# A change to a kernel

A Trainium2 kernel in raw Bass. Each change is traced through the code before it is run; then its result is given, and at the end why.

## The inputs

The reference program's inputs, by name, type and shape:

~~~text
x: float32 [8, 256, 128]
ctx_1024: float32 [8, 64, 128]
mask_BxSxS2_bk0: bool [8, 256, 64]
L0_xattn_ln1_g: float32 [128]
L0_xattn_ln1_b: float32 [128]
L0_xattn_ln2_g: float32 [128]
L0_xattn_ln2_b: float32 [128]
L0_xattn_ln3_g: float32 [128]
L0_xattn_ln3_b: float32 [128]
L0_xattn_a1_wq: float32 [128, 128]
L0_xattn_a1_wk: float32 [128, 128]
L0_xattn_a1_wv: float32 [128, 128]
L0_xattn_a1_wo: float32 [128, 128]
L0_xattn_a1_bo: float32 [128]
L0_xattn_a2_wq: float32 [128, 128]
L0_xattn_a2_wk: float32 [128, 128]
L0_xattn_a2_wv: float32 [128, 128]
L0_xattn_a2_wo: float32 [128, 128]
L0_xattn_a2_bo: float32 [128]
L0_xattn_ff_w1: float32 [128, 1024]
L0_xattn_ff_b1: float32 [1024]
L0_xattn_ff_w2: float32 [512, 128]
L0_xattn_ff_b2: float32 [128]
L0_xattn_d_q1: float32 [1]
L0_xattn_d_k1: float32 [1]
L0_xattn_d_v1: float32 [1]
L0_xattn_d_w1: float32 [1]
L0_xattn_d_q2: float32 [1]
L0_xattn_d_k2: float32 [1]
L0_xattn_d_v2: float32 [1]
L0_xattn_d_w2: float32 [1]
L1_xattn_qn_w: float32 [128]
L1_xattn_qn_b: float32 [128]
L1_xattn_cn_w: float32 [128]
L1_xattn_cn_b: float32 [128]
L1_xattn_n2_w: float32 [128]
L1_xattn_n2_b: float32 [128]
L1_xattn_q_w: float32 [128, 128]
L1_xattn_kv_w: float32 [128, 256]
L1_xattn_proj_w: float32 [128, 128]
L1_xattn_proj_b: float32 [128]
L1_xattn_fc1_w: float32 [128, 512]
L1_xattn_fc1_b: float32 [512]
L1_xattn_fc2_w: float32 [512, 128]
L1_xattn_fc2_b: float32 [128]
L2_xattn_W_qkv: float32 [384, 128]
L2_xattn_b_qkv: float32 [384]
L2_xattn_W_o: float32 [128, 128]
L2_xattn_b_o: float32 [128]
L2_xattn_ln_gamma: float32 [128]
L2_xattn_ln_beta: float32 [128]
L3_xattn_sa_wq: float32 [128, 128]
L3_xattn_sa_bq: float32 [128]
L3_xattn_sa_wk: float32 [128, 128]
L3_xattn_sa_bk: float32 [128]
L3_xattn_sa_wv: float32 [128, 128]
L3_xattn_sa_bv: float32 [128]
L3_xattn_sa_wo: float32 [128, 128]
L3_xattn_sa_bo: float32 [128]
L3_xattn_ca_wq: float32 [128, 128]
L3_xattn_ca_bq: float32 [128]
L3_xattn_ca_wk: float32 [128, 128]
L3_xattn_ca_bk: float32 [128]
L3_xattn_ca_wv: float32 [128, 128]
L3_xattn_ca_bv: float32 [128]
L3_xattn_ca_wo: float32 [128, 128]
L3_xattn_ca_bo: float32 [128]
L3_xattn_ln1_g: float32 [128]
L3_xattn_ln1_b: float32 [128]
L3_xattn_ln2_g: float32 [128]
L3_xattn_ln2_b: float32 [128]
L3_xattn_ln3_g: float32 [128]
L3_xattn_ln3_b: float32 [128]
L3_xattn_router_w: float32 [128, 8]
L3_xattn_router_b: float32 [8]
L3_xattn_e_w1: float32 [8, 128, 512]
L3_xattn_e_b1: float32 [8, 512]
L3_xattn_e_w2: float32 [8, 512, 128]
L3_xattn_e_b2: float32 [8, 128]
~~~

## The kernel

This version passes the check below. Parts that the changes do not touch are left out, as marked.

~~~python
from collections import Counter
from contextlib import ExitStack
import numpy as np
import concourse.bass as bass
from concourse import mybir
F32 = mybir.dt.float32
BF16 = mybir.dt.bfloat16
F16 = mybir.dt.float16
U8 = mybir.dt.uint8
I8 = mybir.dt.int8
ALU = mybir.AluOpType
ACT = mybir.ActivationFunctionType
AX = mybir.AxisListType
P = 128
NBATCH = 8
SEQ = 256
CTX = 64
D = 128
H = 16
# ... lines 20 to 29 left out
WEIGHT_SCALE = 64.0
# ... lines 31 to 33 left out
class Attention:
    def __init__(self, name, over_self, norm="pre", bias=True):
        self.name, self.over_self = name, over_self
# ... lines 37 to 41 left out
        self.units = NBATCH * self.per_batch
        self.steps = 2 * self.per_batch
        self.table, n, m, s = {}, 0, 0, 0
        for p in range(self.first, self.last + 1):
            for t in range(self.steps):
                for j, items in enumerate(self.rounds[t % self.per_batch]):
# ... lines 48 to 57 left out
    def batch(self, p, t, kind):
        return 2 * p + (t - self.delay.get(kind, 0)) // self.per_batch + self.ahead[kind]
# ... lines 60 to 64 left out
    def round(self, p, t, j):
        if t < 0:
            p, t = p - 1, t + self.steps
        if j >= len(self.rounds[t % self.per_batch]):
# ... lines 69 to 74 left out
    def rounds_before(self, p, t):
        if t < 0:
            p, t = p - 1, t + self.steps
        if isinstance(p, int):
            return 1 + self.ordinal(max((at[0] for key, at in self.table.items() if key < (p, t, 0)), default=-1))
        t = next(x for x in range(t, self.steps) if self.rounds[x % self.per_batch])
        return self.round(p, t, 0)[0]
# ... lines 82 to 109 left out
class QuantAttention(Attention):
# ... lines 111 to 114 left out
    def shape(self):
        self.heads = UNIT // self.keys
        self.per_batch = 2 * H // self.heads
# ... lines 118 to 156 left out
LAYERS = [
# ... lines 158 to 179 left out
BIASED = 8
HI_BY_VECTOR = 1
STEPS = ["q1", "k1", "v1", "w1", "q2", "k2", "v2", "w2"]
def counts(layer):
# ... lines 184 to 186 left out
                 chunk_turned=NCHUNK, chunk_hT=NCHUNK, up=n, act=n, down=n if layer.experts > 1 else NCHUNK,
                 taken=NCHUNK * layer.experts)
        if layer.norm == "post":
            c["x_scaled"] = NBATCH
        if layer.gated:
            c["gated"] = n
        if layer.experts > 1:
            c.update(hT_part=2 * NCHUNK, u_hi=n // 4, split=n, chain=NCHUNK * layer.chain, routed=NCHUNK * 3, route_exp=NCHUNK * 2, logits=NCHUNK * 3)
        return c
    if isinstance(layer, CrossAttention):
        c = dict(t_done=NBATCH, q_done=NBATCH, g_done=NBATCH, hT_made=NBATCH, q_hi=NBATCH, q_lo=NBATCH, x_added=NBATCH,
                 x_based=NBATCH, scored=2 * layer.HALVES, scored_t=2 * layer.HALVES, context_out=NBATCH,
                 valued=2 * NBATCH, den_ready=NBATCH, context_ready=NBATCH, ctx_done=3, ctx_hi=1, ctx_lo=1,
                 ctx_keyed=1, ctx_keyed_v=1, ctx_valued=2)
        for name in ("maxed", "max_hi", "max_split", "max_turned", "max_landed", "exped"):
            c[name] = layer.HALVES
        if layer.norm != "none":
            for name in ("bn", "stats", "eps_added", "rstd", "z"):
                c[name] = NBATCH
        if layer.norm == "post":
            c["x_scaled"] = NBATCH
        c["shifted"] = NBATCH if layer.norm != "none" else 2
        return c
    if isinstance(layer, SelfAttention):
        n, banks = layer.UNITS, layer.UNITS * layer.banks
        c = dict(scored=banks, maxed=banks, scored_t=banks, exped=banks, max_scaled=n, max_hi=n, max_split=n,
                 max_turned=n, max_landed=n, valued=n, keyed=n, keyed_v=n)
        for name in ("t_done", "qk_done", "v_done", "g_done", "hT_made", "qk_hi", "qk_lo", "v_made", "x_added", "x_based",
                     "bn", "stats", "eps_added", "rstd", "shifted", "z", "x_scaled", "context_out", "den_ready",
                     "context_ready"):
            c[name] = NBATCH
        return c
    n = layer.units
    c = dict(round_done=layer.total[0], round_free=layer.total[0], part=layer.total[1],
# ... lines 221 to 226 stand in the diff
TOTAL, BASE = Counter(), []
for _layer in LAYERS:
    BASE.append(Counter(TOTAL))
    for _name, _count in counts(_layer).items():
        TOTAL[_name] += _count
SEMAPHORES = list(TOTAL)
def following(index):
    return (LAYERS[index + 1], BASE[index + 1]) if index + 1 < len(LAYERS) else None
A1, A2 = LAYERS[0], LAYERS[1]
JOINED = [(A1, A1.last, 0), (A2, -1, 1), (A1, A1.last, 1), (A2, -1, 2), (A1, A1.last, 2), (A2, -1, 3)]
JOINED += [x for t in range(4) for x in ((A1, A1.last, 3 + t), (A2, 0, t))]
LAST_ROUND = (A1.last, 6)
F0 = LAYERS[2]
TAIL = [(A2, 4, 0), (A2, 4, 1), (F0, 0, None), (A2, 4, 2), (F0, 0, 0), (A2, 4, 3), (F0, 0, 1), (A2, 5, 0), (F0, 0, 2),
        (A2, 5, 1), (F0, 0, 3)]
TURN_BEFORE = (4, 3)
A2.early = sum(key[:2] < (0, 3) for key in A2.table)
A1.late = (A1.table[(*LAST_ROUND, 0)][0], A2.early)
assert A1.late[0] == A1.total[0] - 1
F0, X1, F1, X2, SA, CA, MOE = LAYERS[2:]
def run_of(layer, first, last):
    return [(layer, n) for n in range(first, last + 1)]
def chunk_of(layer, c, *others):
    plan = []
    for k in range(layer.tiles):
        plan += [(layer, (c, k))] + [x for at, x in others if at == k]
    return plan + [(layer, (c, "end"))] + [x for at, x in others if at == "end"]
def context_of(layer):
    return [(layer, (name,)) for name in ("keys", "values0", "values1", "last")]
PLAN = [(F0, (0, "end"))] + chunk_of(F0, 1)
PLAN += chunk_of(F0, 2, *zip((0, 1, 2, 3), [(X1, ("norm",)), (X1, ("normed",))] + context_of(X1)[:2]))
PLAN += chunk_of(F0, 3, *zip((0, 1, 2, 2, 3, 3), context_of(X1)[2:] + run_of(X1, -4, -1)))
PLAN += run_of(X1, 0, 17) + [(F1, (0, "turn"))]
# ... lines 260 to 276 left out
LAST_ON_SECOND = _last[1][0]
# ... lines 278 to 281 left out
def live(index, count=NBATCH):
    return not isinstance(index, int) or 0 <= index < count
def wait(eng, sem, value):
    if not isinstance(value, int) or value > 0:
        eng.wait_ge(sem, value)
# ... lines 287 to 293 left out
    after = following(LAYERS.index(L))
# ... lines 295 to 297 left out
def build(nc, ins, out):
    with ExitStack() as ctx:
# ... lines 300 to 303 left out
        X = sb("X", [P, NBATCH, 2, D])
# ... lines 305 to 312 left out
        score_scale = sb("score_scale", [P, 2])
        neg_scale = sb("neg_scale", [P, 2])
        out_scale = sb("out_scale", [P, 2])
        ident = sb("ident", [P, P])
        ident16 = sb("ident16", [P, P], F16)
# ... lines 318 to 369 left out
        neg_raw = sb("neg_raw", [P, 4, H])
        neg_max = sb("neg_max", [P, 4, H])
# ... lines 372 to 405 left out
        TP = [bank("turned0"), bank("turned1")]
        CO = bank("context")
        RD = bank("rounds")
        S = {n: ctx.enter_context(nc.semaphore("s_" + n)) for n in SEMAPHORES}
# ... lines 410 to 433 left out
        RDS = [RD, TP[1]]
# ... lines 435 to 438 left out
        def wait_for_bank(eng, L, kind, x):
            before = ROUND[L.name, kind, x][1]
            if before:
                name, count = evicted(before)
                eng.wait_ge(S[name], count)
# ... lines 444 to 453 left out
        LOADS = {
            "x": [(X[:, 0:2, :, :], x_in[:, 0:2])],
# ... lines 456 to 459 left out
            "x_rest": [(X[:, 2:NBATCH, :, :], x_in[:, 2:NBATCH])],
# ... lines 461 to 479 left out
        def _(sp):
            for name in LOAD_ORDER:
                for dst, src in LOADS[name]:
                    sp.dma_start(dst, src).then_inc(loaded[name], 16)
            index = [L.name for L in LAYERS].index("sa")
            L, B = LAYERS[index], BASE[index]
            for n in range(L.UNITS):
                b, u = n // QUADS, n % QUADS
                src = slice(32 * u, 32 * u + 32)
                if u == 0:
                    sp.wait_ge(S["qk_lo"], B["qk_lo"] + b + 1)
                if n in (0, QUADS):
                    sp.wait_ge(S["scored_t"], B["scored_t"] - (8 if n == 0 else 0))
                if n >= QUADS:
                    sp.wait_ge(S["keyed"], B["keyed"] + n - QUADS + 1)
                    sp.wait_ge(S["keyed_v"], B["keyed_v"] + n - QUADS + 1)
                    sp.wait_ge(stacked[u], STACK * b)
                if n >= 2 * QUADS:
                    sp.wait_ge(S["scored_t"], B["scored_t"] + L.banks * (n - 2 * QUADS + 1))
                for x, part in enumerate((0, 1, 0)):
                    sp.dma_start(KS[32 * x:32 * x + 32, u, :], qk_parts[src, b % 2, 1, part, :]).then_inc(stacked[u], 16)
                for x, part in enumerate((0, 0, 1)):
                    sp.dma_start(QS[32 * x:32 * x + 32, b % 2, u, :], qk_parts[src, b % 2, 0, part, :])\
                      .then_inc(stacked[u], 16)
            out_v = out.rearrange("b (t p) d -> p b t d", p=P)
            with sp.Fori(0, NBATCH // 2) as i:
                for u in range(2):
                    b = 2 * i + u
                    sp.wait_ge(fin["done"], b + 1)
                    sp.dma_start(out_v[:, b, :, :], final[:, u, :, :]).then_inc(fin["stored"], 16)
            sp.wait_ge(fin["stored"], 16 * NBATCH)
        @block.tensor
        def _(pe):
            def quant_scores(L, B, p, t):
                n, u, b = L.steps * p + t, t % L.per_batch, t // L.per_batch % 2
                if not live(n, L.units):
# ... lines 516 to 522 stand in the diff
                tile = P * (u // 4 if L.over_self else u)
                dst = SC[t % 2]
                if L.over_self:
                    group = slice(32 * (u % 4), 32 * (u % 4) + 32)
                    for h in (0, 512):
                        if h:
                            wait(pe, S["exped"], B["exped"] + n - 1)
                        last = pe.matmul(dst[:, h:h + 512], QS[group, b, 0, tile:tile + P], KBD[group, b, h:h + 512],
                                         start=True, stop=True)
                else:
                    for g in range(2):
                        group = slice(64 * g, 64 * g + 64)
                        if g:
                            wait(pe, S["subbed"], B["subbed"] + n - 1)
                        last = pe.matmul(dst[:, 512 * g:512 * g + 512], QS[group, b, 0, tile:tile + P],
                                         KBD[group, b, 0:8 * CTX], start=True, stop=True)
                last.then_inc(S["scored"], 1)
            def quant_turn(L, B, p, t):
                t -= L.lag
                n, ring = L.steps * p + t, t % 4
                if not live(n, L.units):
                    return
                made = "normed" if L.over_self else "rounded"
                wait(pe, S[made], B[made] + n + 1)
                wait(pe, S["landed"], B["landed"] + n - 1)
                dst = TP[t % 2][:, :].bitcast(F16)
# ... lines 549 to 554 stand in the diff
                if not live(n, L.units):
                    return
                wait(pe, S["landed"], B["landed"] + n + 1)
                if u == 0:
                    wait(pe, S["context_out"], B["context_out"] + L.batch(p, t, "M"))
                    if not L.over_self:
                        wait(pe, S["v_cast"], B["v_cast"] + L.batch(p, t, "M") + 1)
                src, at = PT16[:, t % 2, :], P * (u // 4 if L.over_self else u)
                for j in range(2):
                    for g in range(4):
                        c = 256 * g + P * j
                        value = V16[:, b, j, 4 * g + u % 4, :] if L.over_self else VC16[:, b, 2 * g + j, :]
                        last = pe.matmul(CO[32 * g:32 * g + 32, at:at + P], value, src[:, c:c + P],
                                         start=(j == 0 and (u % 4 == 0 or not L.over_self)),
                                         stop=(j == 1 and (u % 4 == 3 or not L.over_self)), skip_group_check=True)
                last.then_inc(S["valued"], 1)
            def query_scores(L, B, n, k):
                if not live(n, L.UNITS):
                    return
                u, b = n % QUADS, n // QUADS
                if k == 0:
                    pe.wait_ge(stacked[u], STACK * (b + 1))
                    pe.wait_ge(S["keyed"], B["keyed"] + n + 1)
                    pe.wait_ge(S["keyed_v"], B["keyed_v"] + n + 1)
                m = L.banks * n + k
                dst = SQ[m % 2]
                wait(pe, S["maxed"], B["maxed"] + max(m - 1, 0))
                keys = KBD[0:96, b % 2, UNIT * u:UNIT * u + UNIT].rearrange("p (g k) -> p g k", g=4)
                i, heads, kn = (0, slice(0, 4), P) if k == 0 else (1, slice(2 * k - 2, 2 * k), SEQ)
                view = dst.rearrange("p (g k) -> p g k", k=kn)
                pe.matmul(view, QS[0:96, b % 2, u, P * i:P * i + P], keys[:, heads, 0:kn], start=True, stop=False,
                          skip_group_check=True)
                pe.matmul(view[:, :, kn - P:kn], ident_b[:, :], causal_b[:, 0, None, :].to_broadcast([P, 512 // kn, P]),
                          start=False, stop=True, skip_group_check=True).then_inc(S["scored"], 1)
            def turn_halves(L, B, n):
# ... lines 590 to 593 left out
                for i in range(2):
                    last = pe.transpose(TP[0][:, :].bitcast(F16)[:, P * i:P * i + P], max_halves[:, n % 2, i, :],
                                        ident16[:, :])
                last.then_inc(S["max_turned"], 1)
            def turn_parts(L, B, n, ring):
# ... lines 599 to 602 left out
                for i in range(2):
                    last = pe.transpose(TP[0][:, :].bitcast(BF16)[:, P * i:P * i + P], max_parts[:, ring, i, :],
                                        ident_b[:, :])
                last.then_inc(S["max_turned"], 1)
            def key_scores(L, B, n, k):
# ... lines 608 to 614 left out
                kt, heads, qn = (0, range(2 * k, 2 * k + 2), SEQ) if k < 2 else (1, range(4), P)
                view = SK[m % 2].rearrange("p (g q) -> p g q", q=qn)
                for i, g in enumerate(heads):
# ... lines 618 to 620 left out
                pe.matmul(view[:, :, 0:P], ident_b[:, :], causal_b[:, 1, None, :].to_broadcast([P, 512 // qn, P]),
# ... lines 622 to 670 left out
            def half_scores(L, B, n):
                if not live(n, L.HALVES):
                    return
                b, a, ring = n // 2, n % 2, n // 2 % 4
# ... lines 675 to 684 left out
                wait(pe, S["maxed"], B["maxed"] + n)
                if L.masked:
                    for x in range(2):
                        pe.matmul(SQ[x].rearrange("p (i g k) -> p i g k", i=2, g=QUADS), ident_b[:, :],
                                  mask_b[:, b, :, None, :].to_broadcast([P, 2, QUADS, CTX]), start=True, stop=False,
                                  skip_group_check=True)
                for i in range(2):
                    for part, (q, k) in enumerate(((0, 0), (0, 1), (1, 0))):
                        for x in range(2):
                            group = slice(32 * (2 * a + x), 32 * (2 * a + x) + 32)
                            last = pe.matmul(SQ[x][:, 256 * i:256 * i + 256], q_parts[group, ring, q, P * i:P * i + P],
# ... lines 696 to 700 left out
            def half_keys(L, B, n):
                if not live(n, L.HALVES):
                    return
                b, a, ring = n // 2, n % 2, n // 2 % 4
# ... lines 705 to 707 left out
                if L.masked:
                    for x in range(2):
                        pe.matmul(SK[x].rearrange("p (j q) -> p j q", j=2), ident_b[:, :],
                                  maskT_b[:, b, None, :].to_broadcast([P, 2, SEQ]), start=True, stop=False,
                                  skip_group_check=True)
                for j in range(2):
                    for part, (q, k) in enumerate(((0, 0), (0, 1), (1, 0))):
                        for x in range(2):
                            group = slice(32 * (2 * a + x), 32 * (2 * a + x) + 32)
                            pe.matmul(SK[x][:, 256 * j:256 * j + 256],
                                      KCTX[group, b, k, 2 * j:2 * j + 2, :].rearrange("p g k -> p (g k)"),
                                      q_parts[group, ring, q, :], start=(not L.masked and j == 0 and part == 0),
# ... lines 720 to 741 left out
            def cross_round(L, B, kind, x):
# ... lines 743 to 746 left out
                if kind == "T":
# ... lines 748 to 751 left out
                    for i in range(2):
                        src = X[:, x, i, :] if L.norm == "none" else z[:, x % 2, i, :]
# ... lines 754 to 807 left out
            def round_of(L, B, p, t, j):
# ... lines 809 to 811 left out
                wait(pe, S["round_free"], B["round_free"] + at[0])
                bank = RD
                items = [x for x in L.rounds[t % L.per_batch][j] if live(L.batch(p, t, x[0][0]))]
# ... lines 815 to 822 left out
                        wait(pe, S["context_out"], B["context_out"] + batch + 1)
                        for i in range(2):
                            last = pe.matmul(dst[:, P * i:P * i + P], context[:, b, P * i:P * i + P], w(L.name + "_o"),
                                             start=True, stop=True)
                    elif kind == "V" and L.over_self:
                        for i in range(2):
                            last = pe.matmul(dst[:, P * i:P * i + P], hT[:, b, P * i:P * i + P], w(L.name + "_v"),
                                             start=True, stop=True)
                    elif kind == "V":
                        last = pe.matmul(dst[:, 0:P], ctxT[:, batch, :, :].rearrange("p a k -> p (a k)"),
                                         w(L.name + "_v"), start=True, stop=True)
                    elif kind[0] == "Q" or L.over_self:
                        weight = by_unit[:, "QK".index(kind[0]), :] if L.name == "a1" else w(f"{L.name}_{kind[0].lower()}")
                        last = pe.matmul(dst, weight, hT[:, b, :], start=True, stop=True)
                    else:
                        last = pe.matmul(dst[:, 0:CTX], w(L.name + "_k"), ctxT[:, batch, 0, :], start=True, stop=True)
                last.then_inc(S["round_done"], 1)
            BANK_READERS = ("exped", "maxed", "subbed", "landed", "max_landed", "context_out", "round_free", "act",
                            "hT_made", "q_lo", "qk_lo", "v_made", "x_added", "ctx_lo", "ctx_valued", "gated", "taken", "chunk_hT", "routed")
            def early_chunk(L, c, k):
                B = BASE[LAYERS.index(L)]
                if k is None:
                    pe.wait_ge(S["round_free"], B["round_free"] - 2)
                    chunk_turn(L, B, c)
                    return
                up(L, B, c, k)
                if k > 0:
                    down(L, B, c, k - 1)
            def quant_step(L, p, t):
                if L is F0:
                    early_chunk(L, p, t)
                    return
                if L is A2 and isinstance(p, int) and (p, t) == TURN_BEFORE:
# ... lines 856 to 861 stand in the diff
                quant_values(L, B, p, t)
                if n_rounds > 1:
                    round_of(L, B, p, t, 1)
            def attention(L, B):
                L.run_quant(pe, quant_step)
            def chunk_turn(L, B, c):
                wait(pe, S["z"], B["z"] + 2 * c + 2)
                if isinstance(c, int) and (L.name, "C", c) in ROUND:
                    wait_for_bank(pe, L, "C", c)
                else:
                    wait(pe, S["chunk_hT"], B["chunk_hT"] + c)
                dst = bank_of(L, "C", c)
                for i in range(4):
                    last = pe.transpose(dst[:, P * i:P * i + P], z[:, i // 2, i % 2, :], ident[:, :])
                last.then_inc(S["chunk_turned"], 1)
            def up(L, B, c, k):
                n = L.tiles * c + k
                dst, h = SC[k % 2], hT[:, :, :].rearrange("p a k -> p (a k)")
                if k == 0:
                    wait(pe, S["chunk_hT"], B["chunk_hT"] + c + 1)
                wait(pe, S["act"], B["act"] + n - 1)
                if L is F1 and c == 0 and k < 2:
                    pe.wait_ge(S["exped" if k else "maxed"], B["exped" if k else "maxed"])
                if L.gated:
                    wait(pe, S["gated"], B["gated"] + n - 1)
                    if isinstance(c, int) and (c, k) in ((0, 0), (0, 1)):
                        pe.wait_ge(S["exped"], B["exped"] + k - 1)
                    pe.matmul(dst[:, 512:1024], ff0_up[:, FF + P * k:FF + P * k + P], h, start=True, stop=True)
                    last = pe.matmul(dst[:, 0:512], ff0_up[:, P * k:P * k + P], h, start=True, stop=True)
                else:
                    last = pe.matmul(dst[:, 0:512], ff1_up[:, P * k:P * k + P], h, start=True, stop=True)
                last.then_inc(S["up"], 1)
            def down(L, B, c, k):
# ... lines 895 to 902 left out
                for i in range(4):
                    last = pe.matmul(TP[0][:, P * i:P * i + P], U[:, k % 2, P * i:P * i + P], weight[:, k, :],
# ... lines 905 to 928 left out
            def experts(L, B):
# ... lines 930 to 940 left out
                def down(c, k):
# ... lines 942 to 945 left out
                    if isinstance(c, int) and (c, k) == (0, 4):
                        name, count = evicted(LAST_ON_SECOND)
                        pe.wait_ge(S[name], count)
# ... lines 949 to 952 left out
                    for i in range(4):
                        dst = TP[e % 2][:, P * i:P * i + P]
# ... lines 955 to 994 left out
                def head(c, k):
# ... lines 996 to 1001 left out
                    if k == "first":
                        pe.wait_ge(weights_split, 6 * EXPERTS)
                        pe.wait_ge(S["maxed"], B["maxed"])
                        pe.wait_ge(S["exped"], B["exped"])
                        up(c, 0)
                        up(c, 1)
                for layer, step in HEAD:
                    if layer is L:
                        head(*step)
                    else:
                        plan_step(layer, step)
                chunk(0, True)
                with pe.Fori(1, NCHUNK - 1) as c:
                    chunk(c, True)
                chunk(NCHUNK - 1, False)
            pe.wait_ge(loaded["a"], N_LOADS["a"])
            pe.wait_ge(setup_v, V_SETUP)
            pe.wait_ge(regrouped, 1)
            for i, L in enumerate((A1, A2)):
                if L is A2:
                    pe.wait_ge(loaded["b"], N_LOADS["b"])
                    pe.wait_ge(loaded["ff"], N_LOADS["ff"])
                attention(L, BASE[i])
            for s in BANK_READERS:
                if s != "chunk_hT":
                    wait(pe, S[s], BASE[2][s])
            for L, step in PLAN:
                plan_step(L, step)
            experts(MOE, BASE[-1])
        @block.scalar
        def _(act):
            def quant_exps(L, B, p, t):
                n, ring = L.steps * p + t, t % 4
                if not live(n, L.units):
# ... lines 1036 to 1043 stand in the diff
                                          bias=neg_max[:, ring, h:h + 1], scale=scale,
                                          accum_out=row_sum[:, ring, h:h + 1])
                    if h == (1 if L.over_self else BIASED - 1):
                        last.then_inc(S["exped_half"], 1)
                if not L.over_self:
                    act.wait_ge(S["subbed"], B["subbed"] + n + 1)
                    rest = E[:, ring, CTX * BIASED:]
                    last = act.activation(rest, rest, ACT.Exp, scale=scale)
                last.then_inc(S["exped"], 1)
            def land_halves(L, B, n):
                if not live(n, L.UNITS):
                    return
                act.wait_ge(S["max_turned"], B["max_turned"] + n + 1)
                wait(act, S["scored_t"], B["scored_t"] + L.banks * (n - 2 * QUADS + 1))
                act.activation(QS[96:P, n // QUADS % 2, n % QUADS, :], TP[0][96:P, :].bitcast(F16)[:, 0:SEQ], ACT.Copy)\
                   .then_inc(S["max_landed"], 1)
            def exps(L, B, n, k):
                if not live(n, L.UNITS):
                    return
                m = L.banks * n + k
                act.wait_ge(S["scored_t"], B["scored_t"] + m + 1)
                if k == 0:
                    wait(act, S["valued"], B["valued"] + n - 1)
                act.activation(PT[:, n % 2, 512 * k:512 * k + 512], SK[m % 2], ACT.Exp).then_inc(S["exped"], 1)
            def parts_hi(L, B, x):
                if not live(x):
                    return
                src = bank_of(L, "QK", x)
                act.wait_ge(S["qk_done"], B["qk_done"] + x + 1)
                if x >= 2:
                    for u in range(QUADS):
                        act.wait_ge(stacked[u], STACK * (x - 1))
                for i in range(2):
                    last = act.activation(qk_parts[:, x % 2, i, 0, :], src[:, SEQ * i:SEQ * i + SEQ], ACT.Identity,
# ... lines 1078 to 1093 left out
            def context_hi(L, B):
# ... lines 1095 to 1103 left out
                else:
                    ins_ = act.activation(dst, src, ACT.Copy)
                ins_.then_inc(S["ctx_hi"], 1)
            def make_masks():
                act.wait_ge(loaded["b"], N_LOADS["b"])
                act.activation(maskT_b[:, :, :].rearrange("p b q -> p (b q)"), maskT_u8.rearrange("p b q -> p (b q)"),
                               ACT.Copy, scale=MASKED)
                act.activation(mask_b[:, :, :, :].rearrange("p b t k -> p (b t k)"),
                               mask_u8.rearrange("p b t k -> p (b t k)"), ACT.Copy, scale=MASKED).then_inc(masks_made, 1)
            def queries_hi(L, B, x):
# ... lines 1114 to 1121 left out
                else:
                    ins_ = act.activation(dst, src, ACT.Copy)
                ins_.then_inc(S["q_hi"], 1)
            def take_turned(L, B, x):
# ... lines 1126 to 1129 left out
                if L.norm == "none":
                    ins_ = act.activation(dst, src, ACT.Copy)
                else:
                    ins_ = act.activation(dst, src, ACT.Identity, bias=col(L.name + "_b"), scale=col(L.name + "_g"))
                ins_.then_inc(S["hT_made"], 1)
            def half_land(L, B, n):
# ... lines 1136 to 1139 left out
                act.activation(max_in[:, n % 2, :], TP[0][:, :].bitcast(BF16)[:, 0:SEQ], ACT.Copy)\
# ... lines 1141 to 1149 left out
            def cross_take_context(L, B, x):
# ... lines 1151 to 1154 left out
                act.activation(raw_context[:, x % 2, :], CO[:, :], ACT.Copy).then_inc(S["context_out"], 1)
            def cross_normed(L, B, x):
# ... lines 1157 to 1164 left out
                for i in range(2):
                    last = act.activation(z[:, x % 2, i, :], X[:, y, i, :], ACT.Identity, bias=shift[:, x % 2, i:i + 1],
                                          scale=rstd[:, x % 2, i:i + 1])
# ... lines 1168 to 1180 left out
            def round_off(L, B, p, t):
                n, ring = L.steps * p + t - 2, (t - 2) % 4
# ... lines 1183 to 1186 left out
                act.activation(E16[:, ring, :], E[:, ring, :], ACT.Copy, bias=HALF).then_inc(S["rounded"], 1)
            def quant_take_context(L, B, p, t):
                if (t - L.lag - 1) % L.per_batch:
# ... lines 1190 to 1193 left out
                act.wait_ge(S["valued"], B["valued"] + L.per_batch * (batch + 1))
                scale = out_scale[:, 0:1] if L.name == "a1" else out_scale[:, 1:2]
                act.activation(context[:, b, :], CO[:, 0:SEQ], ACT.Copy, scale=scale).then_inc(S["context_out"], 1)
            def cross_casts(L, B, p, t):
                at = L.round(p, t, 0)
                batch, b = L.batch(p, t, "Q"), L.batch(0, t, "Q") % 2
                if live(batch):
                    act.wait_ge(S["round_free"], B["round_free"] + at[0] + 1)
                    act.activation(QS[:, b, 0, :], q8[:, at[3], 0:SEQ], ACT.Copy).then_inc(S["q_cast"], 1)
                at = L.round(p, t, 1)
                batch, b = L.batch(p, t, "V"), L.batch(0, t, "V") % 2
                if live(batch):
                    act.wait_ge(S["round_free"], B["round_free"] + at[0] + 1)
                    wait(act, S["valued"], B["valued"] + L.per_batch * (batch - 1))
                    src = q8[:, at[3], 0:P].rearrange("p (g m a c) -> p g m a c", g=4, m=2, a=2)
                    for i in range(2):
# ... lines 1210 to 1212 left out
                        last = act.activation(dst, src[rows_, :, :, i, :], ACT.Copy)
                    last.then_inc(S["v_cast"], 1)
            def quant_step(L, p, t):
# ... lines 1216 to 1223 left out
                if not L.over_self and t % L.per_batch == 0:
# ... lines 1225 to 1250 left out
            def experts(L, B):
# ... lines 1252 to 1254 left out
                def chunk(c):
                    for k in range(L.tiles):
# ... lines 1257 to 1260 left out
                        last = act.activation(U_full[:, k % 4, :], banks[k % 4], ACT.Gelu, bias=bias,
                                              scale=1 / WEIGHT_SCALE)
                        if k % 4 != HI_BY_VECTOR:
                            last = act.activation(U_parts[:, k % 4, 0, :], banks[k % 4], ACT.Gelu, bias=bias,
                                                  scale=1 / WEIGHT_SCALE)
                        last.then_inc(S["act"], 1)
                chunk(0)
                with act.Fori(1, NCHUNK) as c:
                    chunk(c)
            act.wait_ge(setup_v, V_SETUP)
            for i, L in enumerate((A1, A2)):
                if L is A2:
                    act.wait_ge(loaded["ff"], N_LOADS["ff"])
                attention(L, BASE[i])
            for L, step in PLAN + HEAD:
                plan_step(L, step)
            experts(MOE, BASE[-1])
        @block.vector
        def _(dve):
            def norm_stats(B, batch, b, name="bn", name2="stats", sems=S):
                for i in range(2):
                    last = dve.bn_stats(bn[:, b, i, :], X[:, batch, i, :])
                last.then_inc(sems[name], 1)
                wait_apart(dve, sems[name], B[name] + batch + 1, dve_order)
                for i in range(2):
                    last = dve.bn_aggr(mv[:, b, i, :], bn[:, b, i, :])
                last.then_inc(sems[name2], 1)
            def norm_apply(B, batch, b, sems=S, z=z):
                wait(dve, sems["rstd"], B["rstd"] + batch + 1)
                for i in range(2):
                    last = dve.tensor_scalar(z[:, b, i, :], X[:, batch, i, :], mv[:, b, i, 0:1], rstd[:, b, i:i + 1],
                                             ALU.subtract, ALU.mult)
                last.then_inc(sems["z"], 1)
            def quant_maxima(L, B, p, t):
                n, ring = L.steps * p + t, t % 4
                if not live(n, L.units):
# ... lines 1297 to 1308 stand in the diff
                                      ALU.subtract).then_inc(S["subbed"], 1)
            def maxima(L, B, n, k):
                if not live(n, L.UNITS):
                    return
                m, ring = L.banks * n + k, n % 2
                if k == 0:
                    wait(dve, S["max_split"], B["max_split"] + n - 1)
                dve.wait_ge(S["scored"], B["scored"] + m + 1)
                if k == 0:
                    dst, src = neg_quad[:, ring, 0, :], SQ[m % 2].rearrange("p (h k) -> p h k", k=P)
                else:
                    dst, src = neg_quad[:, ring, 1, 2 * k - 2:2 * k], SQ[m % 2].rearrange("p (h k) -> p h k", k=SEQ)
                dve.tensor_reduce(dst, src, AX.X, ALU.max, negate=True).then_inc(S["maxed"], 1)
            def invert_sums(L, B, p, t):
                n, pair, ring = L.steps * p + t - 2, L.steps // 2 * p + (t - 2) // 2, slice((t - 2) % 4, (t - 2) % 4 + 2)
                if t % 2 or not live(n, L.units):
                    return
                dve.wait_ge(S["exped"], B["exped"] + n + 2)
                sums = row_sum[:, ring, 0:L.heads]
                if not L.over_self:
                    dve.tensor_reduce(row_sum[:, ring, BIASED:], E[:, ring, CTX * BIASED:].rearrange(
                        "p r (h k) -> p r h k", k=CTX), AX.X, ALU.add).then_inc(S["row_summed"], 1)
                    dve.wait_ge(S["row_summed"], B["row_summed"] + pair + 1)
                i = STEPS.index("w1" if L.name == "a1" else "w2")
                dve.tensor_scalar(row_sum_w[:, ring, 0:L.heads], sums, steps[:, i:i + 1], None, ALU.mult)\
                   .then_inc(S["raw_sum"], 1)
                dve.wait_ge(S["raw_sum"], B["raw_sum"] + pair + 1)
                dve.reciprocal(inv_sum[:, ring, 0:L.heads], row_sum_w[:, ring, 0:L.heads]).then_inc(S["summed"], 1)
            def quant_land(L, B, p, t):
                t -= L.lag
                n, ring = L.steps * p + t, t % 2
                if not live(n, L.units):
                    return
                wait(dve, S["valued"], B["valued"] + n - 1)
                dve.wait_ge(S["turned"], B["turned"] + n + 1)
                dve.tensor_scalar(PT16[:, ring, :], TP[t % 2][:, :].bitcast(F16), HALF + QMAX, -HALF, ALU.min,
                                  ALU.add).then_inc(S["landed"], 1)
            def round_of(L, B, p, t, j):
# ... lines 1347 to 1351 left out
                items = [x for x in L.rounds[t % L.per_batch][j] if live(L.batch(p, t, x[0][0]))]
# ... lines 1353 to 1358 left out
                if items[0][0] == "Q0":
                    int_items(L, B, bank, items, p, t, h, m).then_inc(S["round_free"], 1)
                    return
                for kind, c in items:
# ... lines 1363 to 1366 left out
                    elif kind == "G":
                        dve.wait_ge(S["x_based"], B["x_based"] + batch + 1)
                        x = X[:, batch, :, :]
                        last = dve.tensor_tensor(x, bank[:, c:c + SEQ].rearrange("p (t d) -> p t d", t=2), x, ALU.add)
                    else:
                        if not L.over_self:
                            wait(dve, S["q_cast"], B["q_cast"] + min(batch + 2, NBATCH))
                        else:
                            wait(dve, S["valued"], B["valued"] + L.per_batch * (batch - 1))
                        last = value_item(L, bank, c, b, h, part)
                last.then_inc(S["round_free"], 1)
            def int_items(L, B, bank, items, p, t, h, m):
                for kind, c in items if L.over_self else items[::-1]:
                    i = STEPS.index(kind[0].lower() + L.name[1])
                    nk = SEQ if kind == "Q0" or L.over_self else CTX
                    if kind == "K0":
                        wait(dve, S["keyed"], B["keyed"] + L.batch(p, t, "K"))
# ... lines 1384 to 1461 left out
            def context_values(L, B, half):
# ... lines 1463 to 1467 left out
                for a in range(2):
                    rows_ = slice(CTX * a, CTX * a + CTX)
                    for m in range(2):
                        to, at = dst[rows_, :, :, m, m, a, :], src[rows_, :, :, m, a, :]
                        if L.bias:
                            last = dve.tensor_tensor(to, at, bias[rows_, None, :, m, a, :].to_broadcast([CTX, 4, 4, DH]),
# ... lines 1474 to 1477 left out
            def half_max(L, B, n):
# ... lines 1479 to 1482 left out
                dve.tensor_reduce(neg_half[:, n % 2, :, :, :].rearrange("p x i g -> p (x i g)"),
                                  SC[0][:, :].rearrange("p (h k) -> p h k", k=CTX), AX.X, ALU.max, negate=True)\
                    .then_inc(S["maxed"], 1)
# ... lines 1486 to 1497 left out
            def add_to_x(L, B, x):
# ... lines 1499 to 1503 left out
                dve.tensor_tensor(X[:, x, :, :], src, X[:, x, :, :], ALU.add).then_inc(S["x_added"], 1)
# ... lines 1505 to 1592 left out
            def quant_step(L, p, t):
# ... lines 1594 to 1596 left out
                i, o = LAYERS.index(L), t % L.per_batch
# ... lines 1598 to 1609 left out
                for j in range(len(L.rounds[t % L.per_batch])):
# ... lines 1611 to 1625 left out
            def take(L, B, c):
# ... lines 1627 to 1629 left out
                dve.tensor_tensor(x, TP[0][:, :], x, ALU.add).then_inc(S["taken"], 1)
            def chunk_of_x(c):
                batches = slice(2 * c, 2 * c + 2) if isinstance(c, int) else bass.ds(2 * c, 2)
                return X[:, batches, :, :].rearrange("p b t d -> p (b t d)")
# ... lines 1634 to 1648 left out
            def experts(L, B):
# ... lines 1650 to 1668 left out
                def take(c, e):
# ... lines 1670 to 1674 left out
                    for i in range(4):
                        xi = x[:, P * i:P * i + P]
                        last = dve.scalar_tensor_tensor(xi, TP[e % 2][:, P * i:P * i + P], combine_down[:, i, e:e + 1],
# ... lines 1678 to 1715 left out
                def routing(c, part):
# ... lines 1717 to 1723 left out
                    def wide(i):
                        return route_s[:, i, :, None].to_broadcast([P, 4, EXPERTS])
                    TT, TR = dve.tensor_tensor, dve.tensor_reduce
                    if part == 0:
                        dve.wait_ge(S["logits"], 3 * c + 1)
                        link(TT(v(0), CO[:, 0:4 * EXPERTS].rearrange("p (t e) -> p t e", e=EXPERTS),
                                router_b[:, None, :].to_broadcast([P, 4, EXPERTS]), ALU.add))
                        link(TR(route_s[:, 0, :], v(0), AX.X, ALU.max))
                        link(TT(v(1), v(0), wide(0), ALU.subtract))
                        assert done[0] == EXP1
                    if part == 1:
                        dve.wait_ge(S["route_exp"], 2 * c + 1)
                        link(TR(route_s[:, 1, :], v(2), AX.X, ALU.add))
                        link(dve.reciprocal(route_s[:, 2, :], route_s[:, 1, :]))
                        link(TT(v(3), v(2), wide(2), ALU.mult))
                        link(TR(route_s[:, 3, :], v(3), AX.X, ALU.max))
                    if part == 2:
                        link(TT(v(4), v(3), wide(3), ALU.is_equal))
                        link(TT(v(5), v(4), ranks[:, :, :], ALU.mult))
                        link(TR(route_s[:, 7, :], v(5), AX.X, ALU.max))
                        link(TT(v(8), ranks[:, :, :], wide(7), ALU.is_equal))
                    if part == 3:
                        link(dve.scalar_tensor_tensor(v(7), v(8), -2.0, v(3), ALU.mult, ALU.add))
                        link(TR(route_s[:, 6, :], v(7), AX.X, ALU.max))
                        link(TT(v(4), v(7), wide(6), ALU.is_equal))
                    if part == 4:
                        link(TT(v(5), v(4), ranks[:, :, :], ALU.mult))
                        link(TR(route_s[:, 7, :], v(5), AX.X, ALU.max))
# ... lines 1752 to 1791 left out
            def setup():
# ... lines 1793 to 1811 left out
                link(dve.tensor_tensor(score_scale[:, :], pair[:, :, 0], pair[:, :, 1], ALU.mult))
                link(dve.tensor_scalar(neg_scale[:, :], score_scale[:, :], -SCALE, None, ALU.mult))
                link(dve.tensor_scalar(score_scale[:, :], score_scale[:, :], SCALE, None, ALU.mult))
                link(dve.tensor_tensor(out_scale[:, :], pair[:, :, 2], pair[:, :, 3], ALU.mult))
                link(dve.tensor_copy(ident16[:, :], ident[:, :]))
# ... lines 1817 to 1819 left out
            def setup_float(part):
# ... lines 1821 to 1830 left out
                if part == 1:
                    link(dve.tensor_copy(causal_b[:, :, :], causal_f[:, :, :]))
                    link(dve.tensor_reduce(key_pair[:, :], ident[:, 96:P].rearrange("p (g r) -> p r g", g=QUADS)[:, 0:2, :],
                                           AX.X, ALU.add))
                    link(dve.tensor_tensor(key_max[:, :], key_pair[:, 0:1], key_pair[:, 1:2], ALU.add))
                    link(dve.tensor_scalar(key_max[:, :], key_max[:, :], MAX_SCALE, None, ALU.mult))
                    link(dve.tensor_copy(KS[:, :, :].rearrange("p u k -> p (u k)"),
                                         key_max[:, :].to_broadcast([P, QUADS * SEQ])))
                    link(dve.tensor_reduce(part_rows[:, :], ident[:, :].rearrange("p (q r) -> p r q", q=QUADS)[:, 0:8, :],
                                           AX.X, ALU.add))
                    link(dve.tensor_tensor(half_rows[:, :], part_rows[:, 0:QUADS], part_rows[:, QUADS:], ALU.add))
                    link(dve.tensor_copy(cross_sel[:, :, :].rearrange("p j (e k) -> p (j e) k", e=2),
                                         half_rows[:, :, None].to_broadcast([P, QUADS, CTX])))
# ... lines 1844 to 1866 left out
            for i, L in enumerate((A1, A2)):
# ... lines 1868 to 1870 left out
            wait(dve, S["round_free"], BASE[2]["round_free"])
# ... lines 1872 to 1875 left out
        def _(pool):
# ... lines 1877 to 1881 left out
            def base(L, B, batch, b):
                wait_apart(pool, S["z"], B["z"] + batch + 1, pool_order)
                x = X[:, batch, :, :]
                if L.norm == "post":
                    pool.tensor_tensor(x, z[:, b, :, :], row(L.name + "_g")[:, None, :].to_broadcast([P, 2, D]),
# ... lines 1887 to 1891 left out
                pool.tensor_tensor(x, x, row(name)[:, None, :].to_broadcast([P, 2, D]), ALU.add)\
                    .then_inc(S["x_based"], 1)
            def split_halves(L, B, n):
                if not live(n, L.UNITS):
                    return
                pool.wait_ge(S["maxed"], B["maxed"] + L.banks * (n + 1))
# ... lines 1898 to 1906 left out
            def quad_keys(L, B, n):
# ... lines 1908 to 1916 left out
                last.then_inc(S["keyed"], 1)
# ... lines 1918 to 1925 left out
            def normalise(L, B, p, t):
                n, pair, ring = L.steps * p + t - 2, L.steps // 2 * p + (t - 2) // 2, (t - 2) % 4
# ... lines 1928 to 1930 left out
                if L.over_self:
                    if live(n - 4, L.units):
                        wait_apart(pool, S["turned"], B["turned"] + n - 3, pool_order)
                    for h in range(L.heads):
                        last = pool.tensor_scalar(E16[:, ring, SEQ * h:SEQ * h + SEQ], E[:, ring, SEQ * h:SEQ * h + SEQ],
                                                  inv_sum[:, ring, h:h + 1], HALF, ALU.mult, ALU.add)
                else:
                    e = E[:, ring, :].rearrange("p (h k) -> p h k", h=H)
                    last = pool.tensor_tensor(e, e, inv_sum[:, ring, :, None].to_broadcast([P, H, CTX]), ALU.mult)
                last.then_inc(S["normed"], 1)
            def keys(L, B, p, t):
                if t % L.per_batch:
# ... lines 1943 to 1952 left out
                last.then_inc(S["keyed"], 1)
# ... lines 1954 to 1959 left out
            def half_split(L, B, n):
                if not live(n, L.HALVES):
                    return
                pool.wait_ge(S["maxed"], B["maxed"] + n + 1)
# ... lines 1964 to 1980 left out
            def cross_base(L, B, x):
                if L.norm == "none" and live(x):
                    pool.wait_ge(S["t_done"], B["t_done"] + x + 1)
                    pool.tensor_tensor(X[:, x, :, :], X[:, x, :, :], row(L.name + "_o")[:, None, :].to_broadcast([P, 2, D]),
# ... lines 1985 to 2002 left out
            def quant_step(L, p, t):
                if L is F0:
                    return
                i, o = LAYERS.index(L), t % L.per_batch
# ... lines 2007 to 2033 left out
            def finish(i):
                for u in range(2):
                    inverse_std(Counter(), 2 * i + u, u, "stats", "eps", fin)
                for u in range(2):
# ... lines 2038 to 2041 left out
                    pool.tensor_tensor(final[:, u, :, :], final_z[:, u, :, :], row("out_g")[:, None, :].to_broadcast([P, 2, D]),
                                       ALU.mult).then_inc(fin["scaled"], 1)
                    pool.wait_ge(fin["scaled"], b + 3)
                    pool.tensor_tensor(final[:, u, :, :], final[:, u, :, :],
                                       row("out_b")[:, None, :].to_broadcast([P, 2, D]), ALU.add).then_inc(fin["done"], 1)
# ... lines 2047 to 2104 left out
            def regroup():
                pool.wait_ge(loaded["a"], N_LOADS["a"])
                for i, name in enumerate(("a1_q", "a1_k")):
                    heads = w(name).rearrange("p (i g d) -> p g i d", i=4, g=4)
                    last = pool.tensor_copy(by_unit[:, i, :].rearrange("p (g i d) -> p g i d", g=4, i=4), heads)
# ... lines 2110 to 2115 left out
            for i, L in enumerate((A1, A2)):
# ... lines 2117 to 2190 left out
~~~

## The check

Each version is built for the chip and then run in the instruction-level simulator with its race detector on. The run must end, and the outputs must be finite and agree with the reference within bounds. A version can fail by a data race, a semaphore race, a deadlock, NaN or inf, wrong values, a read of memory that it has not written, or a refusal by the build. The simulator fills memory that was never written with NaN and refuses most reads of bytes that still belong to an earlier tile. The race detector takes semaphore waits and drains, with what follows from them, as order. Queue order serves between TensorE's matmuls and transposes, except in the row-tile case below; on another engine it does not order a compute instruction's write after an earlier compute instruction's read, whatever the distance. It also counts as data races, when nothing orders them, two engines on one PSUM bank and 32-partition quadrant, reads included; two matmuls from different row tiles of one tiling mode into one bank and quadrant; and two Pool instructions in which different Q7 cores both read or both write the same 16 partitions, the cores being counted from each operand's start partition. A wait on an engine's compute instruction covers its earlier compute instructions. Most reads of SBUF or PSUM bytes last written under another tensor's name are refused, padding included.

## Change 1, to the kernel above

~~~diff
--- before.py
+++ after.py
@@ -221,6 +221,8 @@
              bn=NBATCH, stats=NBATCH, eps_added=NBATCH, rstd=NBATCH, z=NBATCH, x_based=NBATCH, context_out=NBATCH)
     c.update(scored=n, maxed=n, exped=n, raw_sum=n // 2, summed=n // 2, normed=n, turned=n, landed=n, valued=n,
              keyed=NBATCH, raw_max=n, exped_half=n)
+    if layer.over_self:
+        c["scaled_max"] = n
     if not layer.over_self:
         c.update(subbed=n, row_summed=n // 2, rounded=n, q_cast=NBATCH, v_cast=NBATCH)
     return c
@@ -516,7 +518,7 @@
                     return
                 wait(pe, S["exped_half"], B["exped_half"] + n - 1)
                 if u == 0:
-                    wait(pe, S["round_free"], B["round_free"] + L.rounds_before(p, t))
+                    wait(pe, S["round_free"], B["round_free"] + L.rounds_before(p, t - L.per_batch + 1))
                     wait(pe, S["keyed"], B["keyed"] + L.batch(p, t, "M") + 1)
                     if not L.over_self:
                         wait(pe, S["q_cast"], B["q_cast"] + L.batch(p, t, "M") + 1)
@@ -549,6 +551,10 @@
                 for k in range(8):
                     last = pe.transpose(dst[:, P * k:P * k + P], E16[:, ring, P * k:P * k + P], ident16[:, :])
                 last.then_inc(S["turned"], 1)
+            def keep_clock(t, count):
+                for i in range(count):
+                    pe.matmul(TP[t % 2][:, :], ident16[:, :], ident16[:, None, :].to_broadcast([P, 4, P]), start=True,
+                              stop=True)
             def quant_values(L, B, p, t):
                 t -= L.lag + 1
                 n, u, b = L.steps * p + t, t % L.per_batch, t // L.per_batch % 2
@@ -856,6 +862,8 @@
                     pe.wait_ge(S["chunk_hT"], 1)
                 B, n_rounds = BASE[LAYERS.index(L)], len(L.rounds[t % L.per_batch])
                 quant_scores(L, B, p, t)
+                if L is A1:
+                    keep_clock(t, 2 if n_rounds > 0 else 4)
                 if n_rounds > 0:
                     round_of(L, B, p, t, 0)
                 quant_turn(L, B, p, t)
@@ -1036,8 +1044,13 @@
                     return
                 scale = score_scale[:, 0:1] if L.name == "a1" else score_scale[:, 1:2]
                 act.wait_ge(S["maxed"], B["maxed"] + n + 1)
+                if L.over_self:
+                    act.activation(neg_max[:, ring, 0:L.heads], neg_raw[:, ring, 0:L.heads], ACT.Copy, scale=score_scale[:, 0:1])\
+                       .then_inc(S["scaled_max"], 1)
                 used = "normed" if L.over_self else "rounded"
                 wait(act, S[used], B[used] + n - 3)
+                if L.over_self:
+                    act.wait_ge(S["scaled_max"], B["scaled_max"] + n + 1)
                 for h in range(L.heads if L.over_self else BIASED):
                     head = slice(L.keys * h, L.keys * h + L.keys)
                     last = act.activation(E[:, ring, head], SC[t % 2][:, head], ACT.Exp,
@@ -1297,12 +1310,14 @@
                     return
                 src = SC[t % 2][:, :].rearrange("p (h k) -> p h k", k=L.keys)
                 dve.wait_ge(S["scored"], B["scored"] + n + 1)
-                dve.tensor_reduce(neg_raw[:, ring, 0:L.heads], src, AX.X, ALU.max).then_inc(S["raw_max"], 1)
-                dve.wait_ge(S["raw_max"], B["raw_max"] + n + 1)
-                biased, layer = (L.heads, 0) if L.over_self else (BIASED, 1)
-                dve.tensor_scalar(neg_max[:, ring, 0:biased], neg_raw[:, ring, 0:biased],
-                                  neg_scale[:, layer:layer + 1], None, ALU.mult).then_inc(S["maxed"], 1)
-                if not L.over_self:
+                if L.over_self:
+                    dve.tensor_reduce(neg_raw[:, ring, 0:L.heads], src, AX.X, ALU.max, negate=True)\
+                       .then_inc(S["maxed"], 1)
+                else:
+                    dve.tensor_reduce(neg_raw[:, ring, 0:L.heads], src, AX.X, ALU.max).then_inc(S["raw_max"], 1)
+                    dve.wait_ge(S["raw_max"], B["raw_max"] + n + 1)
+                    dve.tensor_scalar(neg_max[:, ring, 0:BIASED], neg_raw[:, ring, 0:BIASED], neg_scale[:, 1:2], None,
+                                      ALU.mult).then_inc(S["maxed"], 1)
                     wait(dve, S["rounded"], B["rounded"] + n - 3)
                     dve.tensor_tensor(E[:, ring, CTX * BIASED:].rearrange("p (h k) -> p h k", k=CTX), src[:, BIASED:, :],
                                       neg_raw[:, ring, BIASED:, None].to_broadcast([P, H - BIASED, CTX]),
~~~

### Trace

1. The diff, hunk by hunk:
   - `counts`: adds `scaled_max` = n when `over_self`.
   - `quant_scores`: at `u == 0`, the `round_free` wait uses `rounds_before(p, t - L.per_batch + 1)`.
   - `keep_clock`: dummy matmuls of `ident16` into `TP[t % 2]`, 512 fp32 columns.
   - `quant_step` on TensorE: calls it for A1, 2 or 4 times, between scores and rounds.
   - `quant_exps`: for A1, ScalarE makes `neg_max` from `neg_raw`, increments `scaled_max` and waits on it.
   - `quant_maxima`: the A1 reduction writes a negated maximum and increments `maxed`. The A2 path keeps `raw_max` and `tensor_scalar`.

2. Sizes. `LAYERS[0]` is A1 and `LAYERS[1]` is A2. `quant_exps` and the old `quant_maxima` treat self as "a1" and the other as "a2". With UNIT 1024 (the `SC` view split at 512 agrees), A1 has 4 heads, `per_batch` 8, `steps` 16 and 64 units. A2 has keys 64, 16 heads, `per_batch` 2, `steps` 4 and 16 units.

3. `scaled_max`. For unit 0 in A1, B is 0, one increment is given, and the wait is for 1. Unit 63 waits for 64 and is the 64th increment. The name enters `SEMAPHORES` through `TOTAL`, so `S["scaled_max"]` exists. Only A1 uses it, so no later base depends on it. The count and the increments agree.

4. Values. Before: `neg_max = max * (-SCALE * pair)`. Now: `-max * (SCALE * pair)`. `score_scale` is built beside `neg_scale` in `setup`, and ScalarE waits on `setup_v`. A per-partition scale operand is legal on ScalarE. The bias stays equal.

5. Does ScalarE overwrite `neg_max[:, ring]` while the exps of unit n-4 still read it? Queue order does not settle a write after a read. The chain is: ScalarE waits `maxed` n+1; VectorE waited `scored` n+1; TensorE waited `exped_half` n-1, so unit n-2 reached h = 1 and its earlier instructions are covered. Unit n-4 is finished. The same chain orders the VectorE write of `neg_raw` after ScalarE's read for unit n-4. The read after write within ScalarE is held by `act.wait_ge(S["scaled_max"], B["scaled_max"] + n + 1)`.

6. At the handover, does A2 unit 0 overwrite ring 0 too early? Its scores need `exped_half` 64 - 1 = 63, so A1 unit 62 has passed and unit 60 (ring 0) with it. Unit 63 uses ring 3. These two buffers are ordered.

7. Now the waits removed with the old block. A1 formerly gave `then_inc(S["raw_max"], 1)` and waited on it. In the new A1 branch neither remains:
   `dve.tensor_reduce(neg_raw[:, ring, 0:L.heads], src, AX.X, ALU.max, negate=True).then_inc(S["maxed"], 1)`.
   In A1 the reader of `neg_raw` is ScalarE, which waits `maxed`, so the data order holds.

8. What do bases assume about `raw_max`? The unchanged line is `keyed=NBATCH, raw_max=n, exped_half=n)`, inside an unconditional `c.update`. For A1 it adds 64. `BASE[1]` is copied after A1 was added, so `BASE[1]["raw_max"]` = 64.

9. A2 then runs `dve.wait_ge(S["raw_max"], B["raw_max"] + n + 1)`. Unit 0: the A2 reduction increments `raw_max` from 0 to 1, and VectorE waits for 64 + 0 + 1 = 65. Unit 1 would wait 66 and unit 15 would wait 80, while A2 can give at most 16 in all. VectorE cannot reach a later increment, since it is blocked at the first wait. No printed line outside this function increments `raw_max`; its role is the order inside this one function.

10. Is A2 unit 0 reached, or is it dead code? `JOINED` has `(A1, A1.last, 3)` followed by `(A2, 0, 0)`, where n = 4 * 0 + 0 = 0 and `live(0, 16)` holds. VectorE stops there. ScalarE for A2 unit 0 waits `maxed` 64 + 1, whose increment stands behind the blocked wait. `exped_half` stays at 64. TensorE stops at A2 unit 2 on `exped_half` 64 + 1 at the latest, and the rounds, which need VectorE's `round_free`, stop as well. The output DMA waits for `fin["done"]` for ever.

11. `keep_clock` against landings. Before step t, `quant_values` at step t-1 waited for unit t-lag-2 to be landed. The landing of unit t-lag-1 may be running in bank (t-lag-1) % 2. Dummies go to `TP[t % 2]`, which is the free bank when `lag` is even and the busy one when it is odd. A1's `lag` is set in left-out lines, so this stays open. The operands are legal: fp16 `ident16`, covered by `setup_v`, and 2 KiB in one bank. The following transposes overwrite the dummies' data before the landing that uses it.

12. The weaker `round_free` wait. At A1 t = 8 it now counts rounds before t = 1, and at t = 0 those before (p-1, 9). It is enough if the Q rounds of the batch lie that early. The rounds table and `ahead` are left out, so no race follows from printed lines. The A2 form, t - 1, is open in the same way.

13. Weighing. The stall in step 9 holds on every schedule: the base says 64 increments, A1 gives none, and the first A2 unit waits for 65. A bank race from `keep_clock` or an early `QS` read would come sooner in A1, but each needs an unseen constant to be unfavourable. The forecast is a deadlock at A2's first unit on VectorE.

Verdict before the run: it deadlocks (chance of passing: 2 in 100).

### Result

The version deadlocked.

~~~text
DeadlockException: Deadlock detected!
simulate(): machine quiescent with 32 timeline(s) still parked — deadlock:
  core 0 I-11735: parked on SemWait { wait: SyncWait { sync_type: semaphore, id: 120, ant_name: Some("s_raw_max"), wait_mode: sem_ge_imm, wait_value: Some(65), wait_reg: None }, receive_overhead_ns: 7 }
  core 0 I-14840: parked on SemWait { wait: SyncWait { sync_type: semaphore, id: 102, ant_name: Some("s_part"), wait_mode: sem_ge_imm, wait_value: Some(26), wait_reg: None }, receive_overhead_ns: 35 }
[cut]
~~~

## Trying a fix

Steps 8 and 9 of the trace found this fault: `s_raw_max` is parked at 65, which is `BASE[1]["raw_max"]` of 64 plus unit 0 plus 1, while A1 no longer increments it. The repair must count `raw_max` only for the layer that gives it.

~~~diff
--- before.py
+++ after.py
@@ -221,9 +221,9 @@
              bn=NBATCH, stats=NBATCH, eps_added=NBATCH, rstd=NBATCH, z=NBATCH, x_based=NBATCH, context_out=NBATCH)
     c.update(scored=n, maxed=n, exped=n, raw_sum=n // 2, summed=n // 2, normed=n, turned=n, landed=n, valued=n,
-             keyed=NBATCH, raw_max=n, exped_half=n)
+             keyed=NBATCH, exped_half=n)
     if layer.over_self:
         c["scaled_max"] = n
     if not layer.over_self:
-        c.update(subbed=n, row_summed=n // 2, rounded=n, q_cast=NBATCH, v_cast=NBATCH)
+        c.update(raw_max=n, subbed=n, row_summed=n // 2, rounded=n, q_cast=NBATCH, v_cast=NBATCH)
     return c
 TOTAL, BASE = Counter(), []
~~~

A2 now starts `raw_max` from base 0 and waits for 1 to 16, which its 16 reductions supply. `S["raw_max"]` still exists through A2, and the number of semaphores is unchanged. A1 had already run to its end without a reported race, which speaks for `keep_clock` and the earlier `round_free` count there. The shorter `rounds_before` wait at A2, with t - 1, is less certain, as is the handover between the layers, since the stall hid what follows. Chance of passing: 77 in 100.

The patched version passed the check.

The run confirms the count: with `raw_max` declared for A2 alone, the version passes, though it was not run on a chip. The patch cures the fault, adds no wait and keeps the whole change. No run tested `keep_clock` or the earlier `round_free` count alone.

The forecast says "A1 had already run to its end". That is false: in `JOINED`, `(A1, A1.last, 4)` to `(A1, A1.last, 6)` come after `(A2, 0, 0)`, where VectorE stopped.

## Why change 1 failed

The rule comes from the code: each layer's waits start at `BASE`, the sum of what `counts` declares for the layers before it, so for a semaphore that a later layer waits on in this way, each earlier layer's declared count must equal the increments it really gives. Before the change, A1 incremented the semaphore once per unit, which matched its declaration.

A chip would be harmed too: the Trainium skill's page on debugging hangs names unsatisfiable semaphore waits as a cause of hangs.

The trace in hindsight. The forecast was right, and by the real cause. Steps 8 and 9 decided it.

Step 10 is false in "The output DMA waits for `fin["done"]` for ever": SP must first pass the `sa` loop, whose `n` = 0 trip waits on `qk_lo`, produced by later layers, so it never gets to `fin["done"]`.

Steps 11 and 12 rested on left-out lines: the parity of `lag`, and the rounds table with `ahead`. The failing run does not settle the A2 form in step 12. The patched version keeps both `keep_clock` and the earlier `round_free` count, so the check objects to neither; for a chip that proves nothing.

To carry over. When a change adds, removes or renames a semaphore increment in one layer of a kernel whose waits use summed per-layer counts, compare that layer's declared count with its increments, then compute the next layer's first wait on that semaphore.
